# Self-attention: staging x and the weights inside the output buffer, and computing V as split f32r products over two head pairs at a time

A Trainium2 kernel in raw Bass, reviewed for correctness before it was run.

## The reference

~~~python
import numpy as np
import jax
import jax.numpy as jnp
def _softmax(x, axis=-1):
    return jax.nn.softmax(x, axis=axis)
def _gelu(x):
    return jax.nn.gelu(x, approximate=True)
def _silu(x):
    return jax.nn.silu(x)
def _sigmoid(x):
    return jax.nn.sigmoid(x)
def _layernorm(x, axis=-1, eps=1e-05):
    m = jnp.mean(x, axis=axis, keepdims=True)
    v = jnp.var(x, axis=axis, keepdims=True)
    return (x - m) / jnp.sqrt(v + eps)
def _scatter_add(tgt, idx, src, axis=0):
    return tgt.at[idx].add(src)
def _segment_sum(src, seg, n):
    return jax.ops.segment_sum(src, seg, n)
kernel_name = 'mk_decoder_postln_d1_seqx_r8_1de5f0'
def setup_inputs(seed: int=0):
    np.random.seed(seed)
    _w = jnp.asarray
    def _rec_inputs():
        import jax
        import jax.numpy as jnp
        _rk = jax.random.key(seed)
        x = -0.0002928 + 1 * jax.random.normal(jax.random.fold_in(_rk, 1), (4, 512, 128), jnp.float32)
        _lenS = 512 - jax.random.randint(jax.random.fold_in(_rk, 7), (4,), 0, max(1, 512 // 4) + 1, jnp.int32)
        _lenS2 = 77 - jax.random.randint(jax.random.fold_in(_rk, 8), (4,), 0, max(1, 77 // 4) + 1, jnp.int32)
        _ctx_1024P = jax.random.normal(jax.random.fold_in(_rk, 11), (4, 16, 128), jnp.float32)
        _ctx_1024c = jax.random.dirichlet(jax.random.fold_in(_rk, 511), 0.3 * jnp.ones((16,), jnp.float32), (4, 77))
        _ctx_1024t = jnp.einsum('bsk,bkd->bsd', _ctx_1024c, _ctx_1024P)
        _ctx_1024t = _ctx_1024t * jax.lax.rsqrt(jnp.mean(jnp.square(_ctx_1024t)) + 1e-12) * 0.953939
        ctx_1024 = -1.39393e-06 + 0.999914 * (_ctx_1024t + 0.3 * jax.random.normal(jax.random.fold_in(_rk, 611), (4, 77, 128), jnp.float32))
        return (x, ctx_1024)
    x, ctx_1024 = _rec_inputs()
    def _L0_attn_setup():
        import jax, jax.numpy as jnp
        import numpy as np
        NUM_HEADS = 16
        EMB = 128
        DH = 64
        B, S = (4, 256)
        key = jax.random.key(seed)
        ks = jax.random.split(key, 9)
        sc = lambda fan_in: 1.0 / np.sqrt(fan_in)
        Wq = jax.random.uniform(ks[0], (NUM_HEADS, EMB, DH), minval=-sc(EMB), maxval=sc(EMB))
        Wk = jax.random.uniform(ks[1], (NUM_HEADS, EMB, DH), minval=-sc(EMB), maxval=sc(EMB))
        Wv = jax.random.uniform(ks[2], (NUM_HEADS, EMB, DH), minval=-sc(EMB), maxval=sc(EMB))
        bq = jax.random.uniform(ks[3], (NUM_HEADS, DH), minval=-sc(EMB), maxval=sc(EMB))
        bk = jax.random.uniform(ks[4], (NUM_HEADS, DH), minval=-sc(EMB), maxval=sc(EMB))
        bv = jax.random.uniform(ks[5], (NUM_HEADS, DH), minval=-sc(EMB), maxval=sc(EMB))
        Wo = jax.random.uniform(ks[6], (NUM_HEADS * DH, EMB), minval=-sc(NUM_HEADS * DH), maxval=sc(NUM_HEADS * DH))
        bo = jax.random.uniform(ks[7], (EMB,), minval=-sc(NUM_HEADS * DH), maxval=sc(NUM_HEADS * DH))
        x = jax.random.normal(ks[8], (B, S, EMB), dtype=jnp.float32)
        return {'x': x, 'Wq': Wq, 'Wk': Wk, 'Wv': Wv, 'bq': bq, 'bk': bk, 'bv': bv, 'Wo': Wo, 'bo': bo}
    _L0_attn_all = _L0_attn_setup()
    _L0_attn_in = {k: v for k, v in _L0_attn_all.items() if k in ('Wq', 'Wk', 'Wv', 'bq', 'bk', 'bv', 'Wo', 'bo')}
    del _L0_attn_all
    def _L0_xattn_setup():
        import jax, jax.numpy as jnp
        import numpy as np
        EMBED_DIM = 128
        NUM_HEADS = 16
        DIM_K = EMBED_DIM // NUM_HEADS
        B, S = (2, 256)
        key = jax.random.key(seed)
        ks = jax.random.split(key, 7)
        scale = 1.0 / np.sqrt(EMBED_DIM)
        return {'query': jax.random.normal(ks[0], (B, S, EMBED_DIM), dtype=jnp.float32), 'key': jax.random.normal(ks[1], (B, S, EMBED_DIM), dtype=jnp.float32), 'value': jax.random.normal(ks[2], (B, S, EMBED_DIM), dtype=jnp.float32), 'Wq': jax.random.normal(ks[3], (EMBED_DIM, EMBED_DIM), dtype=jnp.float32) * scale, 'Wk': jax.random.normal(ks[4], (EMBED_DIM, EMBED_DIM), dtype=jnp.float32) * scale, 'Wv': jax.random.normal(ks[5], (EMBED_DIM, EMBED_DIM), dtype=jnp.float32) * scale, 'Wo': jax.random.normal(ks[6], (EMBED_DIM, EMBED_DIM), dtype=jnp.float32) * scale}
    _L0_xattn_all = _L0_xattn_setup()
    _L0_xattn_in = {k: v for k, v in _L0_xattn_all.items() if k in ('Wq', 'Wk', 'Wv', 'Wo')}
    del _L0_xattn_all
    def _L0_ffn_setup():
        import jax, jax.numpy as jnp
        import numpy as np
        FEATURES = 128
        D_IN = 128
        def fp8_gemm_optimized(x, input_scale, kernel, kernel_scale):
            s_in = input_scale[0]
            s_k = kernel_scale[0]
            x_q = (x.astype(jnp.float32) / s_in).astype(jnp.float8_e4m3fn)
            k_q = (kernel.astype(jnp.float32) / s_k).astype(jnp.float8_e4m3fn)
            y = jnp.dot(x_q.astype(jnp.float32), k_q.astype(jnp.float32), preferred_element_type=jnp.float32)
            return y * (s_in * s_k)
        key = jax.random.key(seed)
        kx, kk, kb = jax.random.split(key, 3)
        x = jax.random.normal(kx, (4, 1024, D_IN), dtype=jnp.float32)
        limit = np.sqrt(6.0 / (D_IN + FEATURES)).astype(np.float32)
        kernel = jax.random.uniform(kk, (D_IN, FEATURES), dtype=jnp.float32, minval=-limit, maxval=limit).astype(jnp.bfloat16)
        input_scale = jnp.ones((1,), dtype=jnp.float32)
        kernel_scale = jnp.ones((1,), dtype=jnp.float32)
        bias = jnp.zeros((FEATURES,), dtype=jnp.bfloat16)
        return {'x': x, 'kernel': kernel, 'input_scale': input_scale, 'kernel_scale': kernel_scale, 'bias': bias}
    _L0_ffn_all = _L0_ffn_setup()
    _L0_ffn_in = {k: v for k, v in _L0_ffn_all.items() if k in ('kernel', 'input_scale', 'kernel_scale', 'bias')}
    del _L0_ffn_all
    return {'x': x, 'ctx_1024': ctx_1024, 'L0_attn_Wq': _L0_attn_in['Wq'], 'L0_attn_Wk': _L0_attn_in['Wk'], 'L0_attn_Wv': _L0_attn_in['Wv'], 'L0_attn_bq': _L0_attn_in['bq'], 'L0_attn_bk': _L0_attn_in['bk'], 'L0_attn_bv': _L0_attn_in['bv'], 'L0_attn_Wo': _L0_attn_in['Wo'], 'L0_attn_bo': _L0_attn_in['bo'], 'L0_xattn_Wq': _L0_xattn_in['Wq'], 'L0_xattn_Wk': _L0_xattn_in['Wk'], 'L0_xattn_Wv': _L0_xattn_in['Wv'], 'L0_xattn_Wo': _L0_xattn_in['Wo'], 'L0_ffn_kernel': _L0_ffn_in['kernel'], 'L0_ffn_input_scale': _L0_ffn_in['input_scale'], 'L0_ffn_kernel_scale': _L0_ffn_in['kernel_scale'], 'L0_ffn_bias': _L0_ffn_in['bias']}
def reference(x, ctx_1024, L0_attn_Wq, L0_attn_Wk, L0_attn_Wv, L0_attn_bq, L0_attn_bk, L0_attn_bv, L0_attn_Wo, L0_attn_bo, L0_xattn_Wq, L0_xattn_Wk, L0_xattn_Wv, L0_xattn_Wo, L0_ffn_kernel, L0_ffn_input_scale, L0_ffn_kernel_scale, L0_ffn_bias):
    import jax
    import jax.numpy as jnp
    def _L0_attn_ref(x, Wq, Wk, Wv, bq, bk, bv, Wo, bo):
        import jax, jax.numpy as jnp
        import numpy as np
        NUM_HEADS = 16
        EMB = 128
        DH = 64
        B, S = (4, 256)
        seq_len = x.shape[1]
        q = jnp.einsum('bse,hed->bhsd', x, Wq) + bq[None, :, None, :]
        k = jnp.einsum('bse,hed->bhsd', x, Wk) + bk[None, :, None, :]
        v = jnp.einsum('bse,hed->bhsd', x, Wv) + bv[None, :, None, :]
        scores = jnp.einsum('bhsd,bhtd->bhst', q, k) / jnp.sqrt(jnp.float32(DH))
        causal = jnp.tril(jnp.ones((seq_len, seq_len), dtype=bool))
        scores = jnp.where(causal[None, None, :, :], scores, -jnp.inf)
        attn = jax.nn.softmax(scores, axis=-1)
        out = jnp.einsum('bhst,bhtd->bhsd', attn, v)
        out = out.transpose(0, 2, 1, 3).reshape(x.shape[0], seq_len, NUM_HEADS * DH)
        return out @ Wo + bo
    def _L0_xattn_ref(query, key, value, Wq, Wk, Wv, Wo):
        import jax, jax.numpy as jnp
        import numpy as np
        EMBED_DIM = 128
        NUM_HEADS = 16
        DIM_K = EMBED_DIM // NUM_HEADS
        B, S = (2, 256)
        b, s, e = query.shape
        def proj(x, W):
            y = x @ W.T
            return y.reshape(b, -1, NUM_HEADS, DIM_K).transpose(0, 2, 1, 3)
        q = proj(query, Wq)
        k = proj(key, Wk)
        v = proj(value, Wv)
        scores = jnp.einsum('bhqd,bhkd->bhqk', q, k) / jnp.sqrt(jnp.float32(DIM_K))
        attn = jax.nn.softmax(scores, axis=-1)
        x = jnp.einsum('bhqk,bhkd->bhqd', attn, v)
        x = x.transpose(0, 2, 1, 3).reshape(b, -1, e)
        return x @ Wo.T
    def _L0_ffn_ref(x, kernel, input_scale, kernel_scale, bias):
        import jax, jax.numpy as jnp
        import numpy as np
        FEATURES = 128
        D_IN = 128
        def fp8_gemm_optimized(x, input_scale, kernel, kernel_scale):
            s_in = input_scale[0]
            s_k = kernel_scale[0]
            x_q = (x.astype(jnp.float32) / s_in).astype(jnp.float8_e4m3fn)
            k_q = (kernel.astype(jnp.float32) / s_k).astype(jnp.float8_e4m3fn)
            y = jnp.dot(x_q.astype(jnp.float32), k_q.astype(jnp.float32), preferred_element_type=jnp.float32)
            return y * (s_in * s_k)
        dtype = jnp.bfloat16
        x = x.astype(dtype)
        orig_shape = x.shape
        x2 = x.reshape(-1, x.shape[-1])
        y = fp8_gemm_optimized(x2, input_scale, kernel, kernel_scale)
        y = y.astype(dtype) + bias
        return y.reshape(orig_shape[:-1] + (FEATURES,))
    x = _layernorm(x + _L0_attn_ref(x, L0_attn_Wq, L0_attn_Wk, L0_attn_Wv, L0_attn_bq, L0_attn_bk, L0_attn_bv, L0_attn_Wo, L0_attn_bo), axis=-1)
    x = _layernorm(x + _L0_xattn_ref(x, ctx_1024, ctx_1024, L0_xattn_Wq, L0_xattn_Wk, L0_xattn_Wv, L0_xattn_Wo), axis=-1)
    x = _layernorm(x + _L0_ffn_ref(x, L0_ffn_kernel, L0_ffn_input_scale, L0_ffn_kernel_scale, L0_ffn_bias), axis=-1)
    return x
_drawn_inputs = setup_inputs
def setup_inputs(seed=0):
    import zlib
    import numpy as np
    out = dict(_drawn_inputs(seed))
    spreads = {'L0_ffn_bias': (0.0, 0.1)}
    factors = {'L0_attn_Wq': 2.947, 'L0_attn_Wk': 2.939, 'L0_attn_bq': 8.0, 'L0_attn_bk': 8.0}
    for name, (base, spread) in spreads.items():
        noise = np.random.default_rng([zlib.crc32(name.encode()), seed]).standard_normal(out[name].shape)
        drawn = base * np.exp(spread * noise) if base else spread * noise
        out[name] = jnp.asarray(drawn.astype(out[name].dtype))
    for name, factor in factors.items():
        out[name] = (out[name] * factor).astype(out[name].dtype)
    return out
~~~

## The kernel before

This version passed the check below.

Parts that the change does not touch are left out, as marked.

~~~python
import numpy as np
import concourse.bass as bass
from concourse import mybir
from contextlib import ExitStack
B, S, E = 4, 512, 128
H, D = 16, 64
T = 128
NT = S // T
PAIRS = H // 2
UNITS = PAIRS * B
HALF = [slice(0, D), slice(D, 2 * D)]
def self_attention(nc, banks, attn_t, xT, w_qkv, b_qk, causal, ident_f, later, later_in):
    f32, f32r, bf16 = mybir.dt.float32, mybir.dt.float32r, mybir.dt.bfloat16
    ALU, ACT, AX = mybir.AluOpType, mybir.ActivationFunctionType, mybir.AxisListType
    ctx = ExitStack()
    with ctx:
        sb = lambda name, shape, dt=f32: ctx.enter_context(nc.sbuf_tensor(name, shape, dt))
        sem = lambda name: ctx.enter_context(nc.semaphore(name))
        x_t = sb("x_t", [128, B * S])
        x_hi = sb("x_hi", [128, B * S], f32r)
        x_lo = sb("x_lo", [128, B * S], f32r)
        w_all = sb("w_all", [128, PAIRS, 3, 2 * D])
        w_hi = sb("w_hi", [128, PAIRS, 2, 2 * D], f32r)
        w_lo = sb("w_lo", [128, PAIRS, 2, 2 * D], f32r)
        bias_qk = sb("bias_qk", [128, 2, PAIRS])
        neg_mask = sb("neg_mask", [128, S])
        unused = sb("unused", [128, 2, S], bf16)
        ident_r = sb("ident_r", [128, 128])
        ones64 = sb("ones64", [128, D])
        ones_r = sb("ones_r", [128, 128], f32r)
        q_hi, q_lo, k_hi, k_lo = (sb(n, [128, 3, S], f32r) for n in ("q_hi", "q_lo", "k_hi", "k_lo"))
        v_nat = sb("v_nat", [128, 4, NT, 2 * D])
        neg_max = sb("neg_max", [128, 2, NT, 128])
        shift = sb("shift", [128, 2, S], f32r)
        probs = sb("probs", [128, 2, 2560])
        p_sum = sb("p_sum", [128, 2, 2, S - T])
        ln_sum = sb("ln_sum", [128, S])
        r_near = sb("r_near", [128, S])
        r_neg = sb("r_neg", [128, S])
        st = banks[:, 0:2, :]
        mx = banks[:, 2:4, :]
        aux = [banks[:, 4, :], banks[:, 5, :]]
        o_ps = banks[:, 6, :]
        su = banks[:, 7, :]
        x_in = [sem(f"x_in{b}") for b in range(B)]
        w_in, w_rest_in, const_in = sem("w_in"), sem("w_rest_in"), sem("const_in")
        x_hi_out, x_lo_out, w_hi_out, w_lo_out, filled = (
            sem("x_hi_out"), sem("x_lo_out"), sem("w_hi_out"), sem("w_lo_out"), sem("filled"))
        v_part, qk_part = sem("v_part"), sem("qk_part")
        q_done, k_done, v_done, rows_done = sem("q_done"), sem("k_done"), sem("v_done"), sem("rows_done")
        max_done, st_done, o_done, sum_done = sem("max_done"), sem("st_done"), sem("o_done"), sem("sum_done")
        qh_out, kh_out, v_out, rows_out, exp_out = (
            sem("qh_out"), sem("kh_out"), sem("v_out"), sem("rows_out"), sem("exp_out"))
        ln_out, near_out = sem("ln_out"), sem("near_out")
        ql_out, kl_out, max_out, err_out, neg_out, o_out = (
            sem("ql_out"), sem("kl_out"), sem("max_out"), sem("err_out"), sem("neg_out"), sem("o_out"))
        masked, added, summed = sem("masked"), sem("added"), sem("summed")
        CONSTS = 16 * 3
        AT, STEP = (0, 1024, 1792, 1792 + 256), (512, 384, 384, 384)
        GROUPS = (((0, 0),), ((1, 0),), ((2, 0), (3, 256)))
        FILLS = (((3, 0),), ((2, 0),), ((1, 0), (0, 256)))
        def has(v):
            return 0 <= v < UNITS
        def place(v):
            return v // PAIRS, v % PAIRS
        def p_of(v, j, h, lo, hi):
            at = AT[j] + h * STEP[j]
            return probs[:, v % 2, at + lo:at + hi]
        block = ctx.enter_context(nc.Block())
        @block.tensor
        def _(pe):
            mm = nc.tensor.matmul
            def maxima(v, k):
                if k == 0:
# ... lines 75 to 78 left out
                if v or k:
                    pe.wait_ge(max_out, 3 * v + k)
                for i, at in FILLS[k]:
                    n = (i + 1) * T
                    for h in (0, 1):
                        last = mm(mx[:, h, at:at + n], q_hi[HALF[h], v % 3, i * T:(i + 1) * T], k_hi[HALF[h], v % 3, 0:n],
                                  start=True, stop=True)
                last.then_inc(max_done, 1)
            def scores(v, g):
# ... lines 88 to 91 left out
                if v or g:
                    pe.wait_ge(exp_out, 3 * v + g)
                for j, at in GROUPS[g]:
                    ks, n = slice(j * T, (j + 1) * T), S - j * T
                    for c, (k, q) in enumerate(((k_hi, q_hi), (k_hi, q_lo), (k_lo, q_hi))):
                        for h in (0, 1):
                            mm(st[:, h, at:at + n], k[HALF[h], par, ks], q[HALF[h], par, j * T:S],
                               start=(c == 0), stop=False)
                    if g == 0:
                        pe.wait_ge(rows_out, v + 1)
                    for h in (0, 1):
                        last = mm(st[:, h, at:at + n], ones_r[HALF[h], :], shift[HALF[h], v % 2, j * T:S],
                                  start=False, stop=True)
                last.then_inc(st_done, 1)
            def rows(v):
                pe.wait_ge(max_out, 3 * v + 3)
                for i in range(NT):
                    for h in (0, 1):
                        last = nc.tensor.transpose(mx[:, h, i * D:(i + 1) * D], neg_max[HALF[h], v % 2, i, :],
                                                   ident_r[HALF[h], HALF[h]])
                last.then_inc(rows_done, 1)
            def sums(v):
                pe.wait_ge(summed, v + 1)
                if has(v + 3):
                    pe.wait_ge(v_out, v + 4)
                elif v:
                    pe.wait_ge(o_out, v)
                for h in (0, 1):
                    mm(su[HALF[h], 0:T], ones64[:, :], p_of(v, 0, h, 0, T), start=True, stop=True)
                for h in (0, 1):
                    last = mm(su[HALF[h], T:S], ones64[:, :], p_sum[:, v % 2, h, :], start=True, stop=True)
                last.then_inc(sum_done, 1)
            def weigh(v):
                pe.wait_ge(masked, 3 * v + 3)
                for j in range(NT):
                    for h in (0, 1):
                        last = mm(o_ps[HALF[h], j * T:S], v_nat[:, v % 4, j, HALF[h]], p_of(v, j, h, 0, S - j * T),
                                  start=(j == 0), stop=(j == NT - 1))
                last.then_inc(o_done, 1)
            def values(v, part):
                b, p = place(v)
                if part == 0:
                    if v >= 4:
                        pe.wait_ge(o_out, v - 3)
                    if p == 0:
                        pe.wait_ge(x_in[b], 16)
                else:
                    pe.wait_ge(v_part, 2 * v + 2)
                for i in (0, 1):
                    for h in (0, 1):
                        at, tile = (h + part) % 2, 2 * ((h + part) % 2) + i
                        last = mm(banks[:, 6 + at, i * T:(i + 1) * T],
                                  x_t[HALF[h], b * S + tile * T:b * S + (tile + 1) * T], w_all[HALF[h], p, 2, :],
                                  start=(part == 0 and i == 0), stop=(part == 1), skip_group_check=True)
                        if part == 0 and i == 1:
                            last.then_inc(v_part, 1)
                        if part == 1 and i == 1:
                            last.then_inc(v_done, 1)
            def project(v, part):
                b, p = place(v)
                xs = slice(b * S, (b + 1) * S)
                if part == 0:
                    if b == 0:
                        pe.wait_ge(w_lo_out, p + 1)
                    if p == 0:
                        pe.wait_ge(x_lo_out, b + 1)
                    if v:
                        pe.wait_ge(ql_out, v)
                        pe.wait_ge(kl_out, v)
                else:
                    pe.wait_ge(qk_part, 2 * v + 2)
                for c, (w, x) in enumerate(((w_hi, x_hi), (w_hi, x_lo), (w_lo, x_hi))):
                    for h in (0, 1):
                        qk = (h + part) % 2
                        last = mm(aux[qk], w[HALF[h], p, qk, :], x[HALF[h], xs],
                                  start=(part == 0 and c == 0), stop=(part == 1 and c == 2))
                        if part == 0 and c == 2:
                            last.then_inc(qk_part, 1)
                        if part == 1 and c == 2:
                            last.then_inc((q_done, k_done)[qk], 1)
            def slot(u):
                if has(u):
                    scores(u, 0)
                if has(u + 1):
                    maxima(u + 1, 0)
                if has(u + 2):
                    project(u + 2, 0)
                    values(u + 2, 0)
                if has(u):
                    scores(u, 1)
                if u == -2:
                    project(u + 2, 1)
                if has(u + 1):
                    maxima(u + 1, 1)
                if has(u + 2):
                    values(u + 2, 1)
                if has(u + 2) and u > -2:
                    project(u + 2, 1)
                if has(u):
                    scores(u, 2)
                if has(u + 1):
                    maxima(u + 1, 2)
                if has(u - 1):
                    sums(u - 1)
                    weigh(u - 1)
                if has(u + 1):
                    rows(u + 1)
            pe.wait_ge(w_in, 16)
            pe.wait_ge(const_in, CONSTS)
            pe.wait_ge(filled, 1)
            for u in range(-2, UNITS + 1):
                if u == -1:
                    pe.wait_ge(w_rest_in, 16)
                slot(u)
        @block.scalar
        def _(act):
            act.preload_act_table_set("natural_log_exp_and_others")
            def split_x(b):
                act.wait_ge(x_in[b], 16)
                nc.scalar.copy(x_hi[:, b * S:(b + 1) * S], x_t[:, b * S:(b + 1) * S]).then_inc(x_hi_out, 1)
            def exponentials(v, g):
                act.wait_ge(st_done, 3 * v + g + 1)
                j, n = GROUPS[g][0][0], STEP[g]
                nc.scalar.activation(probs[:, v % 2, AT[j]:AT[j] + 2 * n].rearrange("p (h s) -> p h s", h=2),
                                     st[:, :, 0:n], ACT.Exp, scale=D ** -0.5).then_inc(exp_out, 1)
            def slot(u):
                if has(u):
                    act.wait_ge(rows_done, u + 1)
                    nc.scalar.copy(shift[:, u % 2, :].rearrange("p (i h q) -> p h i q", i=NT, h=2),
                                   mx[:, :, 0:2 * T].rearrange("p h (i q) -> p h i q", i=NT)).then_inc(rows_out, 1)
                    exponentials(u, 0)
                    exponentials(u, 1)
                if has(u + 2):
                    v = u + 2
                    p = place(v)[1]
                    act.wait_ge(v_done, 2 * v + 2)
                    nc.scalar.copy(v_nat[:, v % 4, :, :].rearrange("p (k i) d -> p k (i d)", k=2),
                                   banks[:, 6:8, 0:2 * T]).then_inc(v_out, 1)
                    for w, (done, dst, out) in enumerate(((q_done, q_hi, qh_out), (k_done, k_hi, kh_out))):
                        act.wait_ge(done, v + 1)
                        nc.scalar.activation(dst[:, v % 3, :], aux[w], ACT.Identity,
                                             bias=bias_qk[:, w, p:p + 1]).then_inc(out, 1)
                if has(u):
                    exponentials(u, 2)
                if has(u - 1):
                    act.wait_ge(sum_done, u)
                    nc.scalar.activation(ln_sum[:, :], su, ACT.Ln).then_inc(ln_out, 1)
                    act.wait_ge(ln_out, u)
                    if u >= 2:
                        act.wait_ge(neg_out, u - 1)
                    nc.scalar.activation(r_near[:, :], ln_sum[:, :], ACT.Exp, scale=-1.0).then_inc(near_out, 1)
            split_x(0)
            act.wait_ge(const_in, CONSTS)
            for u in range(-2, UNITS + 1):
                slot(u)
                if u % PAIRS == 2 and u // PAIRS + 1 < B:
                    split_x(u // PAIRS + 1)
        @block.vector
        def _(dve):
            V = nc.vector
            def split_x(b):
                dve.wait_ge(x_hi_out, b + 1)
                xs = slice(b * S, (b + 1) * S)
                V.tensor_tensor(x_lo[:, xs], x_t[:, xs], x_hi[:, xs].bitcast(f32), ALU.subtract).then_inc(x_lo_out, 1)
            def maxima(v, k):
                if k == 0 and v >= 2:
                    dve.wait_ge(rows_done, v - 1)
                dve.wait_ge(max_done, 3 * v + k + 1)
                for i, at in FILLS[k]:
                    n = (i + 1) * T
                    for h in (0, 1):
                        last = V.tensor_tensor_reduce(
                            out=unused[:, h, at:at + n], in0=mx[:, h, at:at + n], in1=neg_mask[:, S - n:S], scale=-1.0,
                            scalar=3.0e38, op0=ALU.add, op1=ALU.min, accum_out=neg_max[:, v % 2, i, h * D:h * D + 1])
                last.then_inc(max_out, 1)
            def low_half(v, w):
                p = place(v)[1]
                ready, hi, lo, out = ((qh_out, q_hi, q_lo, ql_out), (kh_out, k_hi, k_lo, kl_out))[w]
                dve.wait_ge(ready, v + 1)
                V.scalar_tensor_tensor(
                    out=lo[:, v % 3, :], in0=aux[w], scalar=bias_qk[:, w, p:p + 1],
                    in1=hi[:, v % 3, :].bitcast(f32), op0=ALU.add, op1=ALU.subtract).then_inc(out, 1)
            def slot(u):
                if has(u + 1):
                    maxima(u + 1, 0)
                    maxima(u + 1, 1)
                if has(u + 2):
                    low_half(u + 2, 0)
                if has(u + 1):
                    maxima(u + 1, 2)
                if has(u + 2):
                    low_half(u + 2, 1)
                if has(u - 1):
                    b, p = place(u - 1)
                    dve.wait_ge(near_out, u)
                    V.tensor_tensor(su, su, r_near[:, :], ALU.mult).then_inc(err_out, 1)
                    dve.wait_ge(err_out, u)
                    if u >= 2:
                        dve.wait_ge(o_out, u - 1)
                    V.scalar_tensor_tensor(out=r_neg[:, :], in0=su, scalar=2.0, in1=r_near[:, :],
                                           op0=ALU.subtract, op1=ALU.mult).then_inc(neg_out, 1)
                    dve.wait_ge(neg_out, u)
                    dve.wait_ge(o_done, u)
                    V.scalar_tensor_tensor(out=attn_t[:, p, b * S:(b + 1) * S], in0=o_ps, scalar=-1.0,
                                           in1=r_neg[:, :], op0=ALU.mult, op1=ALU.mult).then_inc(o_out, 1)
            split_x(0)
            dve.wait_ge(const_in, CONSTS)
            dve.wait_ge(filled, 1)
            for u in range(-2, UNITS + 1):
                slot(u)
                if u % PAIRS == 2 and u // PAIRS + 1 < B:
                    split_x(u // PAIRS + 1)
        @block.gpsimd
        def _(pool):
            def split_w(p):
                if p == 0:
                    pool.wait_ge(w_in, 16)
                elif p == 1:
                    pool.wait_ge(w_rest_in, 16)
                qk = w_all[:, p, 0:2, :]
                nc.gpsimd.tensor_copy(w_hi[:, p, :, :], qk).then_inc(w_hi_out, 1)
                pool.wait_ge(w_hi_out, p + 1)
                nc.gpsimd.tensor_tensor(w_lo[:, p, :, :], qk, w_hi[:, p, :, :].bitcast(f32),
                                        ALU.subtract).then_inc(w_lo_out, 1)
            def causal(blk, pattern):
                return nc.gpsimd.affine_select(out=blk, in_=blk, compare_op=ALU.is_ge, fill=0.0, base=0,
                                               pattern=pattern + [[1, T]], channel_multiplier=-1)
            def slot(u):
                if u + 3 < PAIRS:
                    split_w(u + 3)
                if not has(u):
                    return
                p, acc = probs[:, u % 2, :], p_sum[:, u % 2, :, :]
                heads = lambda j, lo, hi: p[:, AT[j]:AT[j] + 2 * STEP[j]].rearrange(
                    "p (h s) -> p h s", h=2)[:, :, lo:hi] if j < 3 else p[:, AT[2]:AT[2] + 2 * STEP[2]].rearrange(
                    "p (h s) -> p h s", h=2)[:, :, 256 + lo:256 + hi]
                for j in (0, 1):
                    pool.wait_ge(exp_out, 3 * u + j + 1)
                    causal(heads(j, 0, T), [[0, 2]]).then_inc(masked, 1)
                pool.wait_ge(masked, 3 * u + 2)
                if u >= 2:
                    pool.wait_ge(sum_done, u - 1)
                nc.gpsimd.tensor_tensor(acc[:, :, :], heads(0, T, S), heads(1, 0, S - T), ALU.add).then_inc(added, 1)
                pool.wait_ge(exp_out, 3 * u + 3)
                for j in (2, 3):
                    last = causal(heads(j, 0, T), [[0, 2]])
                last.then_inc(masked, 1)
                pool.wait_ge(masked, 3 * u + 3)
                pool.wait_ge(added, 2 * u + 1)
                nc.gpsimd.tensor_tensor(acc[:, :, T:], acc[:, :, T:], heads(2, 0, 2 * T), ALU.add).then_inc(added, 1)
                pool.wait_ge(added, 2 * u + 2)
                nc.gpsimd.tensor_tensor(acc[:, :, 2 * T:], acc[:, :, 2 * T:], heads(3, 0, T), ALU.add).then_inc(summed, 1)
            split_w(0)
            nc.gpsimd.memset(ones64[:, :], 1.0)
            nc.gpsimd.memset(ones_r[:, :].bitcast(f32), 1.0)
            nc.gpsimd.memset(neg_max[:, :, :, :], 0.0).then_inc(filled, 1)
            for u in range(-2, UNITS):
                slot(u)
        @block.sync
        def _(sp):
            sp.dma_start(w_all[:, 0, :, :], w_qkv[:, 0, :, :]).then_inc(w_in, 16)
            for b in range(B):
                sp.dma_start(x_t[:, b * S:(b + 1) * S], xT[:, b * S:(b + 1) * S]).then_inc(x_in[b], 16)
                if b == 0:
                    sp.dma_start(bias_qk[:, :, :], b_qk).then_inc(const_in, 16)
                    sp.dma_start(neg_mask[:, :], causal).then_inc(const_in, 16)
                    sp.dma_start(ident_r[:, :], ident_f).then_inc(const_in, 16)
                    sp.dma_start(w_all[:, 1:, :, :], w_qkv[:, 1:, :, :]).then_inc(w_rest_in, 16)
            for dst, src in later:
                sp.dma_start(dst, src).then_inc(later_in, 16)
HX, DK = 16, 8
C = 77
F = 128
EPS = 1e-5
GROUP = [slice(32 * g, 32 * g + 32) for g in range(4)]
USES = {
    "n0": "b y0 y2 y3 t1 q1 t3 q3 r2 o10 z0 r3 z1 o20 p21 u2 p30 o30 u3 x1 f1 x2 x3",
    "n1": "y1 t0 q0 r0 t2 q2 r1 p00 o00 p01 o01 p10 u0 p11 o11 u1 p20 x0 f0 o21 z2 p31 o31 z3 f2 f3",
    "x0": "k m00 m03 m05 m11 m14 m17 m20 s01 m24 s02 m27 m31 m32 s11 m34 s20 s13 s21 s30 s23 s32 s33",
    "x1": "v m01 m04 m07 m13 m16 s00 m21 m23 s02 s03 m30 s10 m33 s12 m35 s13 m37 s22 s23 s31 s33",
    "x2": "m02 m10 m06 m12 m15 s00 s01 m22 m25 m26 s03 s10 s11 s12 s20 m36 s21 s22 s30 s31 s32",
}
AT = {(piece, bank): k for bank, uses in USES.items() for k, piece in enumerate(uses.split())}
BANK = {}
for _piece, _bank in AT:
    BANK.setdefault(_piece, []).append(_bank)
def rest_of_layer(nc, banks, attn_t, consts, consts_in, x_nat, out):
    wo_s, bo_s, bv_s, ctx_s, wx_s, mask_s, sel_s, id_f, id_b, fk_s, sc_s, fb_s = consts
    f32, f32r, bf16, i32 = mybir.dt.float32, mybir.dt.float32r, mybir.dt.bfloat16, mybir.dt.int32
    ALU, ACT, AX = mybir.AluOpType, mybir.ActivationFunctionType, mybir.AxisListType
    ctx = ExitStack()
    with ctx:
        sb = lambda name, shape, dt=f32: ctx.enter_context(nc.sbuf_tensor(name, shape, dt))
        sem = lambda name: ctx.enter_context(nc.semaphore(name))
# ... lines 386 to 402 left out
        rstd = sb("rstd", [128, B, NT])
        x_t = sb("x_t2", [128, S])
        q_hi = sb("q2_hi", [128, 3, S], f32r)
        q_lo = sb("q2_lo", [128, 3, S], f32r)
# ... lines 407 to 418 left out
        y_b = sb("y_b", [128, S], bf16)
        place = {"n0": banks[:, 0, :], "n1": banks[:, 1, :], "x0": banks[:, 2:4, :], "x1": banks[:, 4:6, :],
                 "x2": banks[:, 6:8, :]}
        flat = lambda t, b: t[:, b, :, :].rearrange("p i e -> p (i e)")
        filled, taken = ({bank: sem(f"{bank}_{n}") for bank in USES} for n in ("filled", "taken"))
        x_nat_in, stored = sem("x_nat_in"), sem("stored")
        bias_out, kx_hi_out, v2_out, fk_out, zeroed, vx_out, xb_out, prep, sel_out = (
            sem(n + "_x") for n in "bias_out kx_hi_out v2_out fk_out zeroed vx_out xb_out prep sel_out".split())
        (stats_out, mv_out, var_out, pow_out, norm_out, hi_out, cast_out, rs_out, v_out, quant, quant_out, sum_out,
         r_out) = (
            sem(n + "_x") for n in """stats_out mv_out var_out pow_out norm_out hi_out cast_out rs_out v_out quant
            quant_out sum_out r_out""".split())
        LOADS = 16 * len(consts)
        NORMS = "10 11 12 13 20 21 30 22 23 31 32 33".split()
# ... lines 433 to 440 left out
        @block.sync
        def _(sp):
            sp.dma_start(x_s[:, :, :, :], x_nat).then_inc(x_nat_in, 16)
            for b in range(B):
                sp.wait_ge(norm_out, norm_at(3, b) + 1)
                sp.dma_start(out[b, :, :, :], y_out[:, b, :, :]).then_inc(stored, 16)
            sp.wait_ge(stored, 16 * B)
        @block.tensor
        def _(pe):
            mm = nc.tensor.matmul
            def claim(piece, bank=None):
                bank = bank or BANK[piece][0]
# ... lines 453 to 455 left out
            def four(dst, lhs, rhs, done, transpose=False):
                for i in range(NT):
# ... lines 458 to 460 left out
                    else:
                        last = mm(dst[:, sl], lhs(i), rhs, start=True, stop=True)
                last.then_inc(done, 1)
            def bias():
                dst, done = claim("b")
                for p in range(PAIRS):
                    last = mm(dst[:, 0:E], bv_s[:, p:p + 1].broadcast_to([128, 128]), wo_s[:, p, :],
                              start=(p == 0), stop=(p == PAIRS - 1))
                last.then_inc(done, 1)
            def context():
                dst, done = claim("k")
                mm(dst[:, 0, 0:B * C], wx_s[:, 1, :], ctx_s[:, :, :].rearrange("p b k -> p (b k)"),
                   start=True, stop=True).then_inc(done, 1)
                dst, done = claim("v")
                for b in range(B):
                    last = mm(dst[0:C, 0, b * E:(b + 1) * E], ctx_s[:, b, :], wx_s[:, 2, :], start=True, stop=True)
                last.then_inc(done, 1)
            def y(b):
                dst, done = claim(f"y{b}")
                for i in range(NT):
                    at = b * S + i * T
                    for p in range(PAIRS):
                        last = mm(dst[:, i * T:(i + 1) * T], attn_t[:, p, at:at + T], wo_s[:, p, :],
                                  start=(p == 0), stop=(p == PAIRS - 1))
                last.then_inc(done, 1)
            def t(b):
                pe.wait_ge(norm_out, norm_at(1, b) + 1)
                dst, done = claim(f"t{b}")
                four(dst, lambda i: xn[:, b, i, :], id_f[:, :], done, True)
            def q(b):
                wait_taken(pe, f"t{b}")
                dst, done = claim(f"q{b}")
                mm(dst, wx_s[:, 0, :], x_t[:, :], start=True, stop=True).then_inc(done, 1)
            def m(b, k):
                i, part = divmod(k, 2)
# ... lines 496 to 498 left out
                for g in (2 * part, 2 * part + 1):
                    last = mm(dst[:, g % 2, 0:4 * C], q_hi[GROUP[g], b % 3, i * T:(i + 1) * T],
                              kx_hi[GROUP[g], b, :, :].rearrange("p m k -> p (m k)"), start=True, stop=True)
                last.then_inc(done, 1)
            def r(b):
                wait_taken(pe, f"m{b}7")
                dst, done = claim(f"r{b}")
                four(dst, lambda i: top[:, b % 2, i, :], id_f[:, :], done, True)
            def s(b, k):
                if k == 0:
                    wait_taken(pe, f"r{b}")
                    wait_taken(pe, f"q{b}")
                pairs = [claim(f"s{b}{k}", bank) for bank in BANK[f"s{b}{k}"]]
                for c, (lhs, rhs) in enumerate(((kx_hi, q_hi), (kx_hi, q_lo), (kx_lo, q_hi), (neg_sel, shift))):
                    for g in range(4):
                        dst, done = pairs[g // 2]
                        ins = mm(dst[0:C, g % 2, :], lhs[GROUP[g], k, :] if c == 3 else lhs[GROUP[g], b, k, :],
                                 rhs[GROUP[g], b % (2 if c == 3 else 3), :], start=(c == 0), stop=(c == 3))
                        if c == 3 and g % 2:
                            ins.then_inc(done, 1)
            def p(b, part):
                wait_taken(pe, f"s{b}{2 * part + 1}", BANK[f"s{b}{2 * part + 1}"][1])
                dst, done = claim(f"p{b}{part}")
                for a in (0, 1):
                    for g in range(4):
                        last = mm(dst[GROUP[g], :], vx[:, b, 2 * g + part, a, :], p_t[:, 2 * part + a, g, :],
                                  start=(a == 0), stop=(a == 1))
                last.then_inc(done, 1)
            def o(b, part):
                wait_taken(pe, f"p{b}{part}")
                dst, done = claim(f"o{b}{part}")
                four(dst, lambda i: o_t[:, part, i * T:(i + 1) * T], id_f[:, :], done, True)
            def u(b):
                wait_taken(pe, f"o{b}1")
                dst, done = claim(f"u{b}")
                four(dst, lambda i: o_n[:, i, :], id_f[:, :], done, True)
            def z(b):
                wait_taken(pe, f"u{b}")
                dst, done = claim(f"z{b}")
                four(dst, lambda i: on_t[:, i * T:(i + 1) * T], wx_s[:, 3, :], done)
            def x(b):
                pe.wait_ge(quant_out, b + 1)
                dst, done = claim(f"x{b}")
                four(dst[:, 0:S // 2].bitcast(bf16), lambda i: xq[:, b % 2, i * T:(i + 1) * T], id_b[:, :], done, True)
            def f(b):
                wait_taken(pe, f"x{b}")
# ... lines 545 to 561 left out
        @block.scalar
        def _(act):
            copy = nc.scalar.copy
            def take(piece, dst, src=None, bank=None, done=None):
                bank = bank or BANK[piece][0]
                wait_filled(act, piece, bank)
                copy(dst, place[bank] if src is None else src).then_inc(done or taken[bank], 1)
            def t(b):
                if b:
                    wait_filled(act, f"q{b - 1}")
                take(f"t{b}", x_t[:, :])
            def q(b):
                if b >= 3:
                    wait_filled(act, f"s{b - 3}3")
                take(f"q{b}", q_hi[:, b % 3, :], done=hi_out)
            def r(b):
                if b >= 2:
                    wait_filled(act, f"s{b - 2}3")
                take(f"r{b}", shift[:, b % 2, :])
            def s(b, k, half):
                bank = BANK[f"s{b}{k}"][half]
                if b and half == 0 and k % 2 == 0:
                    wait_filled(act, f"p{b - 1}{k // 2}")
                wait_filled(act, f"s{b}{k}", bank)
                nc.scalar.activation(p_t[:, k, 2 * half:2 * half + 2, :], place[bank][0:C, :, :], ACT.Exp, scale=DK ** -0.5
                                     ).then_inc(taken[bank], 1)
            def p(b, part):
                if b:
                    wait_filled(act, f"o{b - 1}{part}")
                take(f"p{b}{part}", o_t[:, part, :])
            def u(b):
                if b:
                    wait_filled(act, f"z{b - 1}")
                take(f"u{b}", on_t[:, :])
            def cast(b):
                act.wait_ge(norm_out, norm_at(2, b) + 1)
                if b:
                    act.wait_ge(quant_out, b)
                copy(x_b[:, :], flat(xn, b)).then_inc(cast_out, 1)
                act.wait_ge(cast_out, b + 1)
                nc.scalar.activation(qv[:, :], x_b[:, :], ACT.Copy, scale=sc_r[:, 0:1]).then_inc(v_out, 1)
            def x(b):
                if b:
                    wait_filled(act, f"f{b - 1}")
                take(f"x{b}", xq_t[:, :], place[BANK[f"x{b}"][0]][:, 0:S // 2].bitcast(bf16))
            def f(b):
                if b:
                    act.wait_ge(r_out, b)
                wait_filled(act, f"f{b}")
                nc.scalar.activation(y_b[:, :], place[BANK[f"f{b}"][0]], ACT.Copy, scale=sc_p[:, 0:1]
                                     ).then_inc(taken[BANK[f"f{b}"][0]], 1)
            act.wait_ge(consts_in, LOADS)
            wait_filled(act, "k")
            for k in range(4):
                last = nc.scalar.activation(kx_hi[:, :, k, :], place["x0"][:, 0, 0:B * C].rearrange("p (b k) -> p b k", b=B),
                                            ACT.Copy, scale=mask_s[:, k:k + 1])
            last.then_inc(kx_hi_out, 1)
            take("v", v2_s[:, :, :].rearrange("p b e -> p (b e)"), place["x1"][0:C, 0, :])
            act.wait_ge(prep, 2)
            t(0); q(0); t(1); q(1); r(0); t(2); q(2); s(0, 0, 0); s(0, 0, 1); s(0, 1, 0); s(0, 1, 1); r(1); t(3)
            p(0, 0); s(0, 2, 0); s(0, 2, 1); q(3); s(0, 3, 0); s(0, 3, 1); s(1, 0, 0); s(1, 0, 1); p(0, 1)
# ... lines 623 to 626 left out
            f(2); cast(3); x(3); f(3)
        @block.gpsimd
        def _(pool):
            P = nc.gpsimd
            heads = vx[:, :, :, :, :].rearrange("k b t a c -> k (b t) a c")
            values = v2_s[:, :, :].rearrange("k b (t a d) -> k (b t) a d", t=8, a=2)
            def norm(l, b):
                n = norm_at(l, b)
# ... lines 635 to 637 left out
                for i in range(NT):
                    last = P.tensor_scalar((y_out if l == 3 else xn)[:, b, i, :], r_s[:, b, i, :], mv[:, b, i, 0:1],
                                           rstd[:, b, i:i + 1], ALU.subtract, ALU.mult)
                last.then_inc(norm_out, 1)
            P.memset(halves[:, :], -0.5).then_inc(zeroed, 1)
# ... lines 643 to 655 left out
            for a in (0, 1):
                P.tensor_copy(heads[:, :, a, 8 * a:8 * a + DK], values[:, :, a, :]).then_inc(vx_out, 1)
            norm(1, 0); norm(1, 1); norm(1, 2); norm(1, 3); norm(2, 0); norm(2, 1); norm(3, 0); norm(2, 2)
            norm(2, 3); norm(3, 1); norm(3, 2); norm(3, 3)
        @block.vector
        def _(dve):
            V = nc.vector
# ... lines 663 to 738 left out
            def fp8(b):
                dve.wait_ge(v_out, b + 1)
                if b >= 2:
                    dve.wait_ge(r_out, b - 1)
# ... lines 743 to 772 left out
_INS = ["xT", "w_qkv", "b_qk", "b_v", "causal", "ident", "x_nat", "wo", "b_o", "ctx_t", "w_x", "row_mask",
        "row_sel", "ident_f", "ffn_k", "scales", "ffn_b"]
def program(nc, a, out):
    ctx = ExitStack()
    with ctx:
        banks = ctx.enter_context(nc.psum_tensor("banks", [128, 8, 512], mybir.dt.float32))
        attn_t = ctx.enter_context(nc.sbuf_tensor("attn_t", [128, PAIRS, B * S], mybir.dt.float32))
        f32, bf16 = mybir.dt.float32, mybir.dt.bfloat16
        consts, later = [], []
        for name, shape, dt in (("wo", [128, PAIRS, E], f32), ("b_o", [128, E], f32), ("b_v", [128, PAIRS], f32),
# ... lines 783 to 786 left out
            t = ctx.enter_context(nc.sbuf_tensor(name + "_s", shape, dt))
            consts.append(t)
            later.append((t[tuple(slice(None) for _ in shape)], a[name]))
        consts_in = ctx.enter_context(nc.semaphore("consts_in"))
        self_attention(nc, banks, attn_t, a["xT"], a["w_qkv"], a["b_qk"], a["causal"], a["ident_f"], later, consts_in)
        rest_of_layer(nc, banks, attn_t, consts, consts_in, a["x_nat"], out)
def kernel(**inputs):
# ... lines 794 to 801 left out
    lay = {
# ... lines 803 to 813 left out
        "row_mask": np.tile(np.repeat(np.eye(4, dtype=np.float32), DK, 0), (4, 1)),
        "row_sel": -np.tile(np.eye(32, 4, dtype=np.float32), (4, 1)),
# ... lines 816 to 822 left out
    a = {k: nc.dram_tensor(k, lay[k].shape, mybir.dt.from_np(lay[k].dtype), kind="ExternalInput").ap() for k in _INS}
    out = nc.dram_tensor("out", (B, T, NT, E), mybir.dt.float32, kind="ExternalOutput").ap()
# ... lines 825 to 828 left out
~~~

## The change

The change saves SBUF by placing the staged `x_t` and `w_all` in parts of `attn_t` that are only written late, in batches 2 and 3. The V projection moves from plain fp32 matmuls to the three-term hi/lo f32r product already used for Q and K. Each call covers 256 output columns (two head pairs) and two row tiles, so an even and an odd unit together fill one `v_nat` slot. V is now computed one unit ahead instead of two, and the waits are renumbered to match.

~~~diff
--- before.py
+++ after.py
@@ -15,22 +15,22 @@
     ctx = ExitStack()
     with ctx:
         sb = lambda name, shape, dt=f32: ctx.enter_context(nc.sbuf_tensor(name, shape, dt))
         sem = lambda name: ctx.enter_context(nc.semaphore(name))
-        x_t = sb("x_t", [128, B * S])
+        x_t = attn_t[:, PAIRS - B:, 2 * S:3 * S]
+        w_all = attn_t[:, :, 3 * S:3 * S + 6 * D].rearrange("e p (n d) -> e p n d", n=3)
         x_hi = sb("x_hi", [128, B * S], f32r)
         x_lo = sb("x_lo", [128, B * S], f32r)
-        w_all = sb("w_all", [128, PAIRS, 3, 2 * D])
-        w_hi = sb("w_hi", [128, PAIRS, 2, 2 * D], f32r)
-        w_lo = sb("w_lo", [128, PAIRS, 2, 2 * D], f32r)
+        w_hi = sb("w_hi", [128, 3, PAIRS, 2 * D], f32r)
+        w_lo = sb("w_lo", [128, 3, PAIRS, 2 * D], f32r)
         bias_qk = sb("bias_qk", [128, 2, PAIRS])
         neg_mask = sb("neg_mask", [128, S])
         unused = sb("unused", [128, 2, S], bf16)
         ident_r = sb("ident_r", [128, 128])
         ones64 = sb("ones64", [128, D])
         ones_r = sb("ones_r", [128, 128], f32r)
         q_hi, q_lo, k_hi, k_lo = (sb(n, [128, 3, S], f32r) for n in ("q_hi", "q_lo", "k_hi", "k_lo"))
-        v_nat = sb("v_nat", [128, 4, NT, 2 * D])
+        v_nat = sb("v_nat", [128, 2, NT, 2, 2 * D])
         neg_max = sb("neg_max", [128, 2, NT, 128])
         shift = sb("shift", [128, 2, S], f32r)
         probs = sb("probs", [128, 2, 2560])
         p_sum = sb("p_sum", [128, 2, 2, S - T])
@@ -111,10 +111,10 @@
                                                    ident_r[HALF[h], HALF[h]])
                 last.then_inc(rows_done, 1)
             def sums(v):
                 pe.wait_ge(summed, v + 1)
-                if has(v + 3):
-                    pe.wait_ge(v_out, v + 4)
+                if has(v + 2):
+                    pe.wait_ge(v_out, v + 3)
                 elif v:
                     pe.wait_ge(o_out, v)
                 for h in (0, 1):
                     mm(su[HALF[h], 0:T], ones64[:, :], p_of(v, 0, h, 0, T), start=True, stop=True)
@@ -124,30 +124,29 @@
             def weigh(v):
                 pe.wait_ge(masked, 3 * v + 3)
                 for j in range(NT):
                     for h in (0, 1):
-                        last = mm(o_ps[HALF[h], j * T:S], v_nat[:, v % 4, j, HALF[h]], p_of(v, j, h, 0, S - j * T),
+                        last = mm(o_ps[HALF[h], j * T:S], v_nat[:, v // 2 % 2, j, v % 2, HALF[h]], p_of(v, j, h, 0, S - j * T),
                                   start=(j == 0), stop=(j == NT - 1))
                 last.then_inc(o_done, 1)
             def values(v, part):
                 b, p = place(v)
                 if part == 0:
-                    if v >= 4:
-                        pe.wait_ge(o_out, v - 3)
-                    if p == 0:
-                        pe.wait_ge(x_in[b], 16)
+                    if v >= 1:
+                        pe.wait_ge(o_out, v - 1)
+                    if b == 0:
+                        pe.wait_ge(w_lo_out, p // 2 * 2 + 2)
                 else:
                     pe.wait_ge(v_part, 2 * v + 2)
-                for i in (0, 1):
+                for c, (w, x) in enumerate(((w_hi, x_hi), (w_hi, x_lo), (w_lo, x_hi))):
                     for h in (0, 1):
-                        at, tile = (h + part) % 2, 2 * ((h + part) % 2) + i
-                        last = mm(banks[:, 6 + at, i * T:(i + 1) * T],
-                                  x_t[HALF[h], b * S + tile * T:b * S + (tile + 1) * T], w_all[HALF[h], p, 2, :],
-                                  start=(part == 0 and i == 0), stop=(part == 1), skip_group_check=True)
-                        if part == 0 and i == 1:
-                            last.then_inc(v_part, 1)
-                        if part == 1 and i == 1:
-                            last.then_inc(v_done, 1)
+                        at = (h + part) % 2
+                        tile = b * S + (v % 2 * 2 + at) * T
+                        last = mm(banks[:, 6 + at, 0:4 * D], x[HALF[h], tile:tile + T],
+                                  w[HALF[h], 2, p // 2 * 2:p // 2 * 2 + 2, :],
+                                  start=(part == 0 and c == 0), stop=(part == 1 and c == 2))
+                        if c == 2:
+                            last.then_inc((v_part, v_done)[part], 1)
             def project(v, part):
                 b, p = place(v)
                 xs = slice(b * S, (b + 1) * S)
                 if part == 0:
@@ -162,9 +161,9 @@
                     pe.wait_ge(qk_part, 2 * v + 2)
                 for c, (w, x) in enumerate(((w_hi, x_hi), (w_hi, x_lo), (w_lo, x_hi))):
                     for h in (0, 1):
                         qk = (h + part) % 2
-                        last = mm(aux[qk], w[HALF[h], p, qk, :], x[HALF[h], xs],
+                        last = mm(aux[qk], w[HALF[h], qk, p, :], x[HALF[h], xs],
                                   start=(part == 0 and c == 0), stop=(part == 1 and c == 2))
                         if part == 0 and c == 2:
                             last.then_inc(qk_part, 1)
                         if part == 1 and c == 2:
@@ -175,17 +174,18 @@
                 if has(u + 1):
                     maxima(u + 1, 0)
                 if has(u + 2):
                     project(u + 2, 0)
-                    values(u + 2, 0)
+                if has(u + 1):
+                    values(u + 1, 0)
                 if has(u):
                     scores(u, 1)
                 if u == -2:
                     project(u + 2, 1)
                 if has(u + 1):
                     maxima(u + 1, 1)
-                if has(u + 2):
-                    values(u + 2, 1)
+                if has(u + 1):
+                    values(u + 1, 1)
                 if has(u + 2) and u > -2:
                     project(u + 2, 1)
                 if has(u):
                     scores(u, 2)
@@ -207,9 +207,9 @@
         def _(act):
             act.preload_act_table_set("natural_log_exp_and_others")
             def split_x(b):
                 act.wait_ge(x_in[b], 16)
-                nc.scalar.copy(x_hi[:, b * S:(b + 1) * S], x_t[:, b * S:(b + 1) * S]).then_inc(x_hi_out, 1)
+                nc.scalar.copy(x_hi[:, b * S:(b + 1) * S], x_t[:, b, :]).then_inc(x_hi_out, 1)
             def exponentials(v, g):
                 act.wait_ge(st_done, 3 * v + g + 1)
                 j, n = GROUPS[g][0][0], STEP[g]
                 nc.scalar.activation(probs[:, v % 2, AT[j]:AT[j] + 2 * n].rearrange("p (h s) -> p h s", h=2),
@@ -220,14 +220,18 @@
                     nc.scalar.copy(shift[:, u % 2, :].rearrange("p (i h q) -> p h i q", i=NT, h=2),
                                    mx[:, :, 0:2 * T].rearrange("p h (i q) -> p h i q", i=NT)).then_inc(rows_out, 1)
                     exponentials(u, 0)
                     exponentials(u, 1)
+                if has(u + 1):
+                    v = u + 1
+                    act.wait_ge(v_done, 2 * v + 2)
+                    if v >= 4:
+                        act.wait_ge(o_done, v // 2 * 2 - 2)
+                    nc.scalar.copy(v_nat[:, v // 2 % 2, v % 2 * 2:v % 2 * 2 + 2, :, :].rearrange("p i a d -> p i (a d)"),
+                                   banks[:, 6:8, 0:4 * D]).then_inc(v_out, 1)
                 if has(u + 2):
                     v = u + 2
                     p = place(v)[1]
-                    act.wait_ge(v_done, 2 * v + 2)
-                    nc.scalar.copy(v_nat[:, v % 4, :, :].rearrange("p (k i) d -> p k (i d)", k=2),
-                                   banks[:, 6:8, 0:2 * T]).then_inc(v_out, 1)
                     for w, (done, dst, out) in enumerate(((q_done, q_hi, qh_out), (k_done, k_hi, kh_out))):
                         act.wait_ge(done, v + 1)
                         nc.scalar.activation(dst[:, v % 3, :], aux[w], ACT.Identity,
                                              bias=bias_qk[:, w, p:p + 1]).then_inc(out, 1)
@@ -251,9 +255,9 @@
             V = nc.vector
             def split_x(b):
                 dve.wait_ge(x_hi_out, b + 1)
                 xs = slice(b * S, (b + 1) * S)
-                V.tensor_tensor(x_lo[:, xs], x_t[:, xs], x_hi[:, xs].bitcast(f32), ALU.subtract).then_inc(x_lo_out, 1)
+                V.tensor_tensor(x_lo[:, xs], x_t[:, b, :], x_hi[:, xs].bitcast(f32), ALU.subtract).then_inc(x_lo_out, 1)
             def maxima(v, k):
                 if k == 0 and v >= 2:
                     dve.wait_ge(rows_done, v - 1)
                 dve.wait_ge(max_done, 3 * v + k + 1)
@@ -307,12 +311,11 @@
                 if p == 0:
                     pool.wait_ge(w_in, 16)
                 elif p == 1:
                     pool.wait_ge(w_rest_in, 16)
-                qk = w_all[:, p, 0:2, :]
-                nc.gpsimd.tensor_copy(w_hi[:, p, :, :], qk).then_inc(w_hi_out, 1)
+                nc.gpsimd.tensor_copy(w_hi[:, :, p, :], w_all[:, p, :, :]).then_inc(w_hi_out, 1)
                 pool.wait_ge(w_hi_out, p + 1)
-                nc.gpsimd.tensor_tensor(w_lo[:, p, :, :], qk, w_hi[:, p, :, :].bitcast(f32),
+                nc.gpsimd.tensor_tensor(w_lo[:, :, p, :], w_all[:, p, :, :], w_hi[:, :, p, :].bitcast(f32),
                                         ALU.subtract).then_inc(w_lo_out, 1)
             def causal(blk, pattern):
                 return nc.gpsimd.affine_select(out=blk, in_=blk, compare_op=ALU.is_ge, fill=0.0, base=0,
                                                pattern=pattern + [[1, T]], channel_multiplier=-1)
@@ -350,9 +353,9 @@
         @block.sync
         def _(sp):
             sp.dma_start(w_all[:, 0, :, :], w_qkv[:, 0, :, :]).then_inc(w_in, 16)
             for b in range(B):
-                sp.dma_start(x_t[:, b * S:(b + 1) * S], xT[:, b * S:(b + 1) * S]).then_inc(x_in[b], 16)
+                sp.dma_start(x_t[:, b, :], xT[:, b * S:(b + 1) * S]).then_inc(x_in[b], 16)
                 if b == 0:
                     sp.dma_start(bias_qk[:, :, :], b_qk).then_inc(const_in, 16)
                     sp.dma_start(neg_mask[:, :], causal).then_inc(const_in, 16)
                     sp.dma_start(ident_r[:, :], ident_f).then_inc(const_in, 16)
~~~

## The check

The check is the build for the chip, then a run in the instruction-level simulator with its race detector on. The run must end, and the outputs must be finite and agree with the reference within bounds. The ways it can end:

A. it passes
B. a data race: two accesses to the same memory (SBUF, PSUM or DRAM) that nothing orders, a PSUM bank conflict among them
C. a semaphore race: a wait that different increments can meet, or an increment or clear that is not ordered with a wait and can change what the wait sees
D. deadlock or hang: instructions wait on each other for ever, whether the build finds the cycle, the simulator stops, or the run times out
E. NaN or inf turns up in an output or on the way
F. wrong values: finite, but they differ from the reference by more than the check allows
G. a read of memory that was never written or still holds another tile's data, or an access out of bounds
H. the build refuses the kernel: no space, an operand or instruction that the hardware rules do not allow, or a check of the builder such as low-precision accumulation
I. the chip stops the program with an error

## The review, before the run

**Staging in `attn_t`.**
- `x_t[:, b, :]` occupies pair 4+b of batch 2, which the vector engine overwrites at unit 20+b. The last `split_x` runs in slot 18.
- ACT's read is ordered by `x_hi_out`. The vector read is ordered by `x_lo_out`, then PE, `q_done` and `qh_out`, back to vector.
- `w_all` for pair p is overwritten at unit 24+p. Pool finishes reading it by slot 4, and PE waits on `w_lo_out` in `project`. Safe.

**Space and shapes.**
- `w_hi` and `w_lo` grow by 4 KiB each, and 20 KiB of staging goes away.
- The Pool copies are [128, 3, 128] on both sides.
- The V moving operand is [64, 2, 128] against a flat 256-column output. The element counts agree and the operand is contiguous. A strict shape check is a small build risk.

**PSUM groups for V.**
- Part 0 puts half 0 in bank 6 and half 1 in bank 7, and part 1 swaps them. `v_part` separates the two parts.
- There is one group per bank, with `start` only at part 0, c=0, and `stop` at part 1, c=2. No other write to banks 6 or 7 falls between the parts.
- `v_part` and `v_done` each gain 2 per unit, which matches the `2 * v + 2` waits.

**`v_nat`.**
- An even unit writes tiles 0 and 1 for both pairs, and an odd unit writes tiles 2 and 3.
- `weigh(v)` follows `pe.wait_ge(v_out, v + 3)`, so both halves have landed. For units 30 and 31, the wait in `sums(29)` already reached 32.
- Reuse is guarded by `act.wait_ge(o_done, v // 2 * 2 - 2)`. At v=4 this needs 2, which `weigh(1)` supplies in slot 2. Safe.

**x and weight readiness for V.**
- `project(v, 0)` has already waited for `x_lo_out` one slot earlier.
- `w_lo_out >= p // 2 * 2 + 2` needs 2, 4, 6 and 8 at units 0, 2, 4 and 6. Pool supplies these in slots -2, 0, 2 and 4, each a slot before PE needs it.

**Early reuse of banks 6 and 7.** `values(1, 0)` in slot 0 follows `project(2, 0)`, which waits `ql_out >= 2`. That lies behind ACT's V copy of unit 0 in ACT order. Safe.

**The `o_out` wait in `values`: the least trusted place.**
- The old call in slot u was `values(u + 2, 0)` with `wait_ge(o_out, v - 3)`, so it needed u-1. Units 0..u-2 were then finished, and those had been weighed by slot u-1.
- The new call in slot u is `values(u + 1, 0)` with `pe.wait_ge(o_out, v - 1)`, so it needs u. That includes unit u-1.
- Unit u-1 is summed and weighed by `sums(u - 1)` and `weigh(u - 1)` near the end of the same PE slot, after this wait.

With numbers:
- In slot 0, v=1 needs `o_out >= 0`, which passes.
- In slot 1, v=2 needs `o_out >= 1`.
- The only increment of `o_out` is the vector engine's write of `attn_t`. Its first one is in vector slot 1, after `dve.wait_ge(near_out, 1)` and `dve.wait_ge(o_done, 1)`.
- `near_out` comes from ACT slot 1, after `act.wait_ge(sum_done, 1)`.
- `sum_done` comes from `sums(0)` and `o_done` from `weigh(0)`. Both sit in PE slot 1 behind the stalled `values(2, 0)`.

PE issues its matmuls in program order and its sequencer stops at the wait, so nothing can overtake it. The cycle is PE, vector, ACT, PE. One slot later in V should have turned `v - 3` into `v - 2`, from v=3 on.

No earlier race or unwritten read turned up in slots -2 to 0. Numerics would match those of Q and K, but the run does not get that far.

Chances: A 2%, B 2%, C 1%, D 89%, E 0.5%, F 1%, G 0.5%, H 3.5%, I 0.5%.

Forecast: D

## The result

The version deadlocked.

~~~text
DeadlockException: Deadlock detected!
simulate(): machine quiescent with 33 timeline(s) still parked — deadlock:
  core 0 I-241: parked on SemWait { wait: SyncWait { sync_type: semaphore, id: 135, ant_name: Some("o_out"), wait_mode: sem_ge_imm, wait_value: Some(1), wait_reg: None }, receive_overhead_ns: 12 }
  core 0 I-3465: parked on SemWait { wait: SyncWait { sync_type: semaphore, id: 120, ant_name: Some("st_done"), wait_mode: sem_ge_imm, wait_value: Some(5), wait_reg: None }, receive_overhead_ns: 8 }
  core 0 I-3467: parked on DeviceAcquire { device: Engine { engine: Activation, component: WAIT_STAGE }, role: OTHER, parts: DeviceParts { mask: 65535, mode: 0 } }
  core 0 I-3469: parked on DeviceAcquire { device: Engine { engine: Activation, component: WAIT_STAGE }, role: OTHER, parts: DeviceParts { mask: 65535, mode: 0 } }
  core 0 I-3471: parked on DeviceAcquire { device: Engine { engine: Activation, component: WAIT_STAGE }, role: OTHER, parts: DeviceParts { mask: 65535, mode: 0 } }
  core 0 I-3473: parked on DeviceAcquire { device: Engine { engine: Activation, component: WAIT_STAGE }, role: OTHER, parts: DeviceParts { mask: 65535, mode: 0 } }
  core 0 I-3475: parked on DeviceAcquire { device: Engine { engine: Activation, component: WAIT_STAGE }, role: OTHER, parts: DeviceParts { mask: 65535, mode: 0 } }
  core 0 I-3477: parked on DeviceAcquire { device: Engine { engine: Activation, component: WAIT_STAGE }, role: OTHER, parts: DeviceParts { mask: 65535, mode: 0 } }
  core 0 I-3479: parked on DeviceAcquire { device: Engine { engine: Activation, component: WAIT_STAGE }, role: OTHER, parts: DeviceParts { mask: 65535, mode: 0 } }
  core 0 I-3481: parked on DeviceAcquire { device: Engine { engine: Activation, component: WAIT_STAGE }, role: OTHER, parts: DeviceParts { mask: 65535, mode: 0 } }
  core 0 I-3489: parked on DeviceAcquire { device: Engine { engine: Activation, component: ISSUE_QUEUE }, role: OTHER, parts: DeviceParts { mask: 65535, mode: 0 } }
  core 0 I-4122: parked on SemWait { wait: SyncWait { sync_type: semaphore, id: 119, ant_name: Some("max_done"), wait_mode: sem_ge_imm, wait_value: Some(8), wait_reg: None }, receive_overhead_ns: 7 }
  core 0 I-4123: parked on DeviceAcquire { device: Engine { engine: DVE, component: WAIT_STAGE }, role: OTHER, parts: DeviceParts { mask: 65535, mode: 0 } }
  core 0 I-4125: parked on DeviceAcquire { device: Engine { engine: DVE, component: WAIT_STAGE }, role: OTHER, parts: DeviceParts { mask: 65535, mode: 0 } }
  core 0
~~~

## The repair

A later version passed the same check. Against the failing version:

~~~diff
--- before.py
+++ after.py
@@ -125,20 +125,20 @@
                 pe.wait_ge(masked, 3 * v + 3)
                 for j in range(NT):
                     for h in (0, 1):
                         last = mm(o_ps[HALF[h], j * T:S], v_nat[:, v // 2 % 2, j, v % 2, HALF[h]], p_of(v, j, h, 0, S - j * T),
                                   start=(j == 0), stop=(j == NT - 1))
                 last.then_inc(o_done, 1)
             def values(v, part):
                 b, p = place(v)
                 if part == 0:
-                    if v >= 1:
-                        pe.wait_ge(o_out, v - 1)
+                    if v >= 3:
+                        pe.wait_ge(o_out, v - 2)
                     if b == 0:
                         pe.wait_ge(w_lo_out, p // 2 * 2 + 2)
                 else:
                     pe.wait_ge(v_part, 2 * v + 2)
                 for c, (w, x) in enumerate(((w_hi, x_hi), (w_hi, x_lo), (w_lo, x_hi))):
                     for h in (0, 1):
                         at = (h + part) % 2
                         tile = b * S + (v % 2 * 2 + at) * T
                         last = mm(banks[:, 6 + at, 0:4 * D], x[HALF[h], tile:tile + T],
~~~

## Why

**The fault.** In `values`, part 0, the changed lines are:

`if v >= 1:`
`    pe.wait_ge(o_out, v - 1)`

PE's `slot(u)` now calls `values(u + 1, 0)`, so in slot u the wait asks for `o_out` to reach u. That requires units 0 to u-1 to be fully read out. Unit u-1 is summed and weighed in the same slot, by `sums(u - 1)` and `weigh(u - 1)`, and those come after `values(u + 1, 0)` in PE's code.

**The first trip that cannot pass.**
- In slot 0, v is 1, and a wait for 0 passes at once.
- In slot 1, v is 2 and the wait is `o_out >= 1`, the value the message shows for I-241.
- PE's order in slot 1 is `scores(1, 0)`, `maxima(2, 0)`, `project(3, 0)`, the wait in `values(2, 0)`, `scores(1, 1)`, `maxima(2, 1)` and so on. `sums(0)` and `weigh(0)` come near the end.

**The other two engines agree with that point.**
- ACT is parked on `st_done` at 5. By `3 * v + g + 1` that is v=1, g=1: `exponentials(1, 1)` in ACT slot 1. `scores(1, 0)` made `st_done` 4. `scores(1, 1)` would make it 5, and it stands behind PE's wait.
- The vector engine is parked on `max_done` at 8. By `3 * v + k + 1` that is v=2, k=1: `maxima(2, 1)` in vector slot 1. PE's matching `maxima(2, 1)` also stands behind the wait.

**The cycle.** Only the vector engine increments `o_out`, and the first increment is at the end of its slot 1. To get there it must pass `maxima(2, 1)`, which needs PE to pass `values(2, 0)`, which needs that increment. Further along the same path, `near_out >= 1` and `o_done >= 1` also need `sums(0)` and `weigh(0)`. PE therefore waits for the vector engine, and the vector engine for PE. ACT and its queued instructions are held behind the same stall. The DeviceAcquire lines shown are instructions queued on ACT and DVE behind their engines' waits.

**The repair.** It changes two lines, to `if v >= 3:` and `pe.wait_ge(o_out, v - 2)`. In slot u the wait now asks for u-1. That increment comes from vector slot u-1, after `weigh(u - 2)` in PE slot u-1. Everything it needs precedes the wait, so the cycle is gone.

The guard is still strong enough. PE last wrote banks 7 and 6, as `su` and `o_ps`, in `sums(u - 2)` and `weigh(u - 2)`, that is, for unit v-3. The vector engine, which also rewrites `su`, has finished with unit v-3 when `o_out` reaches v-2. The repair is thus the exact bound and a cure. For v below 3 no earlier unit has used the banks that way, so skipping the wait loses nothing.

**What has nothing to do with it.** The repair leaves everything else in the change as it was, and the repaired version passes. This covers:
- the staging of `x_t` and `w_all` in `attn_t`;
- the new layouts of `w_hi`, `w_lo` and `v_nat`;
- the three-term V product;
- the `v_out` wait in `sums` and the `o_done` wait on ACT.

**Not settled.** The tool output breaks off after `core 0`, so the remaining parked timelines, any on Pool among them, are not visible. The cycle does not depend on them.

## On a chip

The chip would hang too: the wait is an ordinary semaphore wait on PE, and every increment that could meet it lies behind work that PE has not yet issued. This rests on the code and on the Trainium skill's "Debugging Trainium Hangs", which lists unsatisfiable semaphore waits as a cause of kernel hangs. No chip run is shown.

## The review in hindsight

The review named the faulty line, the trip and the class. The deciding step was to restate the wait per slot rather than per unit: "The new call in slot u is `values(u + 1, 0)` with `pe.wait_ge(o_out, v - 1)`, so it needs u", and then to find the producer "near the end of the same PE slot, after this wait". Its proposed bound, `v - 2` from v=3 on, is what the repair uses.

What the review left out is where the other engines stop. The review traced the increment back through `near_out`, `sum_done` and `o_done`, and gave the cycle as "PE, vector, ACT, PE". Those dependencies exist, but neither engine gets that far. ACT parks at `exponentials(1, 1)` and the vector engine at `maxima(2, 1)`, because `scores(1, 1)` and `maxima(2, 1)` are the next calls after `values(2, 0)` in PE's slot. Reading the next two calls in PE's `slot` would have given the shorter cycle between PE and the vector engine, and the semaphore values 5 and 8 that the tool printed.

## What to carry to other kernels

When a pipeline stage moves to another slot, rewrite every wait in it as a function of the slot and check that nothing the needed increment depends on stands later in the waiting engine's own order. Here one slot's shift called for changing `v - 3` to `v - 2`, and `v - 1` asked for work that the same in-order engine issues later in that slot. For buffer reuse, derive the bound from the last unit that used the buffer before this point in the issuing engine's order. A smaller value can leave the reuse unguarded, and a larger one can wait on the engine's own future.
